# A change to a kernel

A Trainium2 kernel in Tile for eight cores. Each change is traced through the code before it is run; then its result is given, and at the end why.

## The inputs

From the reference program:

~~~python
kernel_name = 'mk_sandwich_d1_jaxref_r4_2ba063'
~~~

The reference program's inputs, by name, type and shape, before any split over the cores:

~~~text
L0_attn_x: bfloat16 [16, 512, 256]
L0_attn_wq: bfloat16 [256, 256]
L0_attn_w_down: bfloat16 [256, 128]
L0_attn_wk_up: bfloat16 [128, 256]
L0_attn_wv_up: bfloat16 [128, 256]
L0_attn_wo: bfloat16 [256, 256]
L0_ffn_w1_w: bfloat16 [1024, 256]
L0_ffn_w1_s: bfloat16 [1024]
L0_ffn_w2_w: bfloat16 [1024, 256]
L0_ffn_w2_s: bfloat16 [1024]
L0_ffn_h1_w: bfloat16 [1024, 1024]
L0_ffn_h1_s: bfloat16 [1024]
L0_ffn_h2_w: bfloat16 [1024, 1024]
L0_ffn_h2_s: bfloat16 [1024]
L0_ffn_w3_w: bfloat16 [256, 1024]
L0_ffn_w3_s: bfloat16 [256]
~~~

## The kernel

This version passes the check below. Lines that stand in the diff are not repeated here, as marked.

~~~python
import numpy as np
import ml_dtypes
from concourse import mybir
import concourse.bass as bass
from concourse.masks import make_identity
AF = mybir.ActivationFunctionType
ALU = mybir.AluOpType
# ... lines 8 to 13 stand in the diff
def rope_tables():
    inv = 1.0 / 10000.0 ** (np.arange(0, 16, 2, dtype=np.float32) / 16)
    ang = np.outer(np.arange(512, dtype=np.float32), inv)
    f = np.arange(128)
    cos = np.cos(ang)[:, (f % 16) // 2].T
    sin = np.sin(ang)[:, (f % 16) // 2].T * np.where(f % 2 == 0, -1.0, 1.0)[:, None]
    return np.stack([cos, sin], axis=1).astype(np.float32).astype(ml_dtypes.bfloat16)
def kernel(tc, ins, outs):
    nc = tc.nc
    out = outs[0]
    from contextlib import ExitStack
    with ExitStack() as st:
        cst = st.enter_context(tc.tile_pool(name="cst", bufs=1))
        wk = st.enter_context(tc.tile_pool(name="wk", bufs=2))
        psS = st.enter_context(tc.tile_pool(name="psS", bufs=1, space=bass.MemoryType.PSUM))
        psO = st.enter_context(tc.tile_pool(name="psO", bufs=1, space=bass.MemoryType.PSUM))
# ... lines 30 to 67 stand in the diff
            return t
# ... lines 69 to 296 stand in the diff
~~~

## The check

Each version is built for the chip and then run in the instruction-level simulator with its race detector on. The run must end, and the outputs must be finite and agree with the reference within bounds. A version can fail by a data race, a semaphore race, a deadlock, NaN or inf, wrong values, a read of memory that it has not written, or a refusal by the build. The simulator fills memory that was never written with NaN and refuses most reads of bytes that still belong to an earlier tile. Tile gives a tile its slot at its first write; tiles of one tag take their slots in the order in which the code first writes them, while other ready work may be reordered; a deadlock over slots is found when the kernel is built. The race detector takes semaphore waits and drains, with what follows from them, as order. Queue order serves between TensorE's matmuls and transposes, except in the row-tile case below; on another engine it does not order a compute instruction's write after an earlier compute instruction's read, whatever the distance. It also counts as data races, when nothing orders them, two engines on one PSUM bank and 32-partition quadrant, reads included; two matmuls from different row tiles of one tiling mode into one bank and quadrant; and two Pool instructions in which different Q7 cores both read or both write the same 16 partitions, the cores being counted from each operand's start partition. A wait on an engine's compute instruction covers its earlier compute instructions. Most reads of SBUF or PSUM bytes last written under another tensor's name are refused, padding included.

## Change 1, to the kernel above

~~~diff
--- before.py
+++ after.py
@@ -8,6 +8,7 @@
 BF = mybir.dt.bfloat16
 F32 = mybir.dt.float32
 EPS = 1e-5
+SYNC = mybir.DependencyInfo(mybir.DependencyClass.Sync, mybir.DependencyReason.DATA)
 NOSYNC = mybir.DependencyInfo(mybir.DependencyClass.NoSync, mybir.DependencyReason.DATA)
 def input_shard_spec():
     return {"L0_attn_x": (("core_a", "core_b", "hbm"), None, None)}
@@ -30,38 +31,68 @@
         psM = st.enter_context(tc.tile_pool(name="psM", bufs=3, space=bass.MemoryType.PSUM))
         def mm(name="mm"):
             return psM.tile([128, 512], F32, name=name, tag="mm")
-        x = [cst.tile([128, 4, 256], BF, name=f"x{b}") for b in range(2)]
+        ident = cst.tile([128, 128], BF, name="ident")
+        make_identity(nc, ident[:])
+        mhalf = cst.tile([128, 4], F32, name="mhalf")
+        nc.vector.memset(mhalf[:], -0.5)
+        epst = cst.tile([128, 1], F32, name="epst")
+        nc.vector.memset(epst[:], EPS)
+        vp = [cst.tile([128, 4, 16, 32], BF, name=f"vp{b}") for b in range(2)]
+        for b in range(2):
+            nc.vector.memset(vp[b][:], 0.0)
+        onesp = cst.tile([128, 8, 32], BF, name="onesp")
+        nc.vector.memset(onesp[:], 0.0)
+        for r in range(8):
+            nc.vector.memset(onesp[:, r, r:32:8], 1.0)
+        mL = cst.tile([128, 128], BF, name="mL")
+        nc.vector.memset(mL[:, 0:64], 0.0)
+        nc.vector.memset(mL[:, 64:128], 1.0)
+        mR = cst.tile([128, 64], BF, name="mR")
+        nc.vector.memset(mR[:], -1e30)
+        nc.scalar.preload_act_table(AF.Sqrt)
+        x = [[cst.tile([128, 2, 256], BF, name=f"x{b}{q}") for q in range(2)] for b in range(2)]
         xin = ins["L0_attn_x"]
         for b in range(2):
-            nc.sync.dma_start(out=x[b][:], in_=xin[b, :, :].rearrange("(t p) f -> p t f", p=128))
+            for q in range(2):
+                nc.sync.dma_start(out=x[b][q][:], in_=xin[b, 256 * q:256 * q + 256, :].rearrange("(t p) f -> p t f", p=128))
+        wd = cst.tile([128, 2, 128], BF, name="wd")
+        nc.scalar.dma_start(out=wd[:], in_=ins["L0_attn_w_down"][:, :].rearrange("(c p) o -> p c o", p=128))
         wq = cst.tile([128, 2, 256], BF, name="wq")
         nc.scalar.dma_start(out=wq[:], in_=ins["L0_attn_wq"][:, :].rearrange("(c p) o -> p c o", p=128))
-        wd = cst.tile([128, 2, 128], BF, name="wd")
-        nc.scalar.dma_start(out=wd[:], in_=ins["L0_attn_w_down"][:, :].rearrange("(c p) o -> p c o", p=128))
         wku = cst.tile([128, 256], BF, name="wku")
         nc.scalar.dma_start(out=wku[:], in_=ins["L0_attn_wk_up"][:, :])
-        wvu = cst.tile([128, 256], BF, name="wvu")
-        nc.scalar.dma_start(out=wvu[:], in_=ins["L0_attn_wv_up"][:, :])
         rt = cst.tile([128, 2, 512], BF, name="rt")
         rtab = nc.inline_tensor(rope_tables(), name="rope_tab")
         nc.scalar.dma_start(out=rt[:], in_=rtab[:, :, :])
+        wvu = cst.tile([128, 256], BF, name="wvu")
+        nc.scalar.dma_start(out=wvu[:], in_=ins["L0_attn_wv_up"][:, :])
+        sel = cst.tile([128, 4, 128], BF, name="sel")
+        r_, c_ = np.arange(128)[:, None], np.arange(128)[None, :]
+        stab = np.stack([(r_ == 32 * (c_ // 32) + 4 * ((c_ // 16) % 2) + blk) for blk in range(4)], axis=1)
+        stab = nc.inline_tensor(stab.astype(np.float32).astype(ml_dtypes.bfloat16), name="sel_tab")
+        nc.scalar.dma_start(out=sel[:], in_=stab[:, :, :])
+        par = cst.tile([128, 2], F32, name="par")
+        ptab = nc.inline_tensor(
+            np.stack([((np.arange(128) // 16) % 2 == e).astype(np.float32) for e in (0, 1)], axis=1), name="par_tab")
+        nc.scalar.dma_start(out=par[:], in_=ptab[:, :])
         wo = cst.tile([128, 2, 256], BF, name="wo")
         nc.scalar.dma_start(out=wo[:], in_=ins["L0_attn_wo"][:, :].rearrange("(c p) o -> p c o", p=128))
         def bcast(name, n):
             t = cst.tile([128, n], BF, name=name + "_b")
-            nc.gpsimd.dma_start(out=t[:], in_=ins[name][:].unsqueeze(0).broadcast_to([128, n]))
+            nc.sync.dma_start(out=t[:], in_=ins[name][:].unsqueeze(0).broadcast_to([128, n]))
             return t
-        def perpart(name):
-            tb = cst.tile([128, 8], BF, name=name + "_pb")
-            nc.gpsimd.dma_start(out=tb[:], in_=ins[name][:].rearrange("(m p) -> p m", p=128), allow_slow_non_contiguous=True)
-            t = cst.tile([128, 8], F32, name=name + "_p")
-            nc.gpsimd.tensor_copy(t[:], tb[:])
-            return t
-        s1b = bcast("L0_ffn_w1_s", 1024)
-        s2b = bcast("L0_ffn_w2_s", 1024)
-        s3b = bcast("L0_ffn_w3_s", 256)
-        h1s = perpart("L0_ffn_h1_s")
-        h2s = perpart("L0_ffn_h2_s")
+        srow = cst.tile([32, 128], BF, name="srow")
+        for i, nm in enumerate(("w1", "w2", "h1", "h2")):
+            nc.scalar.dma_start(out=srow[8 * i:8 * i + 8, :], in_=ins[f"L0_ffn_{nm}_s"][:].rearrange("(m p) -> m p", p=128))
+        scol = cst.tile([128, 32], F32, name="scol")
+        hs1 = cst.tile([128, 8], F32, name="hs1")
+        cs12 = cst.tile([128, 8], F32, name="cs12")
+        def scales():
+            pt = psM.tile([128, 32], BF, name="pt", tag="mm")
+            nc.tensor.transpose(pt[:], srow[:], ident[0:32, 0:32])
+            nc.vector.tensor_copy(scol[:], pt[:])
+            nc.vector.tensor_scalar(hs1[:], scol[:, 0:8], 0.5, None, op0=ALU.mult)
+            nc.vector.tensor_tensor(cs12[:], hs1[:], scol[:, 8:16], op=ALU.mult)
         def loadT(name, ci, o):
             t = cst.tile([128, ci, o], BF, name=name + "T")
             nc.sync.dma_start_transpose(t[:], ins[name][:, :])
@@ -69,228 +100,420 @@
         w1r = loadT("L0_ffn_w1_w", 2, 1024)
         w2r = loadT("L0_ffn_w2_w", 2, 1024)
         h1T = loadT("L0_ffn_h1_w", 8, 1024)
+        s3b = bcast("L0_ffn_w3_s", 256)
         h2T = loadT("L0_ffn_h2_w", 8, 1024)
         w3r = loadT("L0_ffn_w3_w", 8, 256)
-        ident = cst.tile([128, 128], BF, name="ident")
-        make_identity(nc, ident[:])
-        mhalf = cst.tile([128, 4], F32, name="mhalf")
-        nc.vector.memset(mhalf[:], -0.5)
-        par = cst.tile([128, 2], F32, name="par")
-        ptab = nc.inline_tensor(
-            np.stack([((np.arange(128) // 16) % 2 == e).astype(np.float32) for e in (0, 1)], axis=1), name="par_tab")
-        nc.scalar.dma_start(out=par[:], in_=ptab[:, :])
-        onesp = cst.tile([128, 2, 32], BF, name="onesp")
-        nc.gpsimd.memset(onesp[:], 0.0)
-        nc.gpsimd.memset(onesp[:, 0, 0:16], 1.0)
-        nc.gpsimd.memset(onesp[:, 1, 16:32], 1.0)
-        w1T = cst.tile([128, 2, 1024], BF, name="w1T")
-        w2T = cst.tile([128, 2, 1024], BF, name="w2T")
-        w3T = cst.tile([128, 8, 256], BF, name="w3T")
-        def fold():
-            for c in range(2):
-                nc.gpsimd.tensor_tensor(w1T[:, c, :], w1r[:, c, :], s1b[:], op=ALU.mult)
-                nc.gpsimd.tensor_tensor(w2T[:, c, :], w2r[:, c, :], s2b[:], op=ALU.mult)
-            nc.gpsimd.tensor_tensor(w3T[:], w3r[:], s3b[:].unsqueeze(1).broadcast_to([128, 8, 256]), op=ALU.mult)
-        def ln_stats(srcs, n):
-            stt = wk.tile([128, n, 6], F32, name="stt", tag=f"stt{n}", bufs=4)
-            mv = wk.tile([128, n, 2], F32, name="mv", tag=f"mv{n}", bufs=4)
-            rs = wk.tile([128, n], F32, name="rs", tag=f"rs{n}", bufs=4)
-            for i, s in enumerate(srcs):
-                nc.vector.bn_stats(stt[:, i, :], s)
-            for i in range(n):
-                nc.vector.bn_aggr(mv[:, i, :], stt[:, i, :])
-            nc.vector.tensor_scalar(rs[:], mv[:, :, 1], EPS, None, op0=ALU.add)
-            nc.gpsimd.tensor_tensor(rs[:], rs[:], mhalf[:, 0:n], op=ALU.pow)
-            return mv, rs
-        xnT = [cst.tile([128, 2, 512], BF, name=f"xnT{b}") for b in range(2)]
-        qT = [cst.tile([128, 2, 512], BF, name=f"qT{b}") for b in range(2)]
-        kT = [cst.tile([128, 2, 2, 512], BF, name=f"kT{b}") for b in range(2)]
-        latT = [cst.tile([128, 512], BF, name=f"latT{b}") for b in range(2)]
-        vp = [cst.tile([128, 4, 16, 32], BF, name=f"vp{b}") for b in range(2)]
-        for b in range(2):
-            nc.gpsimd.memset(vp[b][:], 0.0)
+        h1s, h2s = scol[:, 16:24], scol[:, 24:32]
+        w1T, w2T, w3T = w1r, w2r, w3r
+        def fold3():
+            for c in range(8):
+                nc.gpsimd.tensor_tensor(w3T[:, c, :], w3r[:, c, :], s3b[:], op=ALU.mult)
+        class Op:
+            __slots__ = ("eng", "cost", "fn", "deps", "acq", "rel", "prio", "fin", "seq", "at")
+        ops = []
+        def op(eng, cost, fn, deps=(), acq=(), rel=(), prio=0, at=0):
+            o = Op()
+            o.eng, o.cost, o.fn, o.deps, o.acq, o.rel, o.prio, o.fin, o.seq, o.at = eng, cost, fn, list(deps), list(acq), list(rel), prio, None, len(ops), at
+            ops.append(o)
+            return o
+        POOLS = {"mm": 3, "S": 1, "po": 1, "P": 3}
+        def schedule():
+            free = {"PE": 0, "ACT": 0, "DVE": 0, "POOL": 0}
+            relt = {p: [] for p in POOLS}
+            held = {}
+            pending = list(ops)
+            done = set()
+            while pending:
+                cands = {}
+                for o in pending:
+                    if any(d.fin is None for d in o.deps):
+                        continue
+                    t = max(free[o.eng], o.at)
+                    for d in o.deps:
+                        t = max(t, d.fin + (60 if d.eng == o.eng else 170))
+                    ok = True
+                    need = {}
+                    for p in o.acq:
+                        k = len(relt[p]) + need.get(p, 0)
+                        need[p] = need.get(p, 0) + 1
+                        if k >= POOLS[p]:
+                            r = relt[p][k - POOLS[p]] if k - POOLS[p] < len(relt[p]) else None
+                            if r is None:
+                                ok = False
+                                break
+                            t = max(t, r + 170)
+                    if ok:
+                        cands.setdefault(o.eng, []).append((t, o))
+                assert cands, [(o.eng, o.seq) for o in pending][:5]
+                best = None
+                for e, l in cands.items():
+                    t0 = min(t for t, _ in l)
+                    pick = min(((o.prio, o.seq, t, o) for t, o in l if t <= t0 + 80), key=lambda z: z[:3])
+                    if best is None or pick[2] < best[0]:
+                        best = (pick[2], pick[3])
+                t, o = best
+                o.fin = t + o.cost
+                free[o.eng] = o.fin
+                held[o] = []
+                for p in o.acq:
+                    held[o].append((p, len(relt[p])))
+                    relt[p].append(None)
+                for r in o.rel:
+                    for p, k in held[r]:
+                        relt[p][k] = o.fin
+                pending.remove(o)
+                o.fn()
+        W512 = 263
+        def stats_ops(key, srcs, deps, prio, psum=False, pre=None):
+            n = len(srcs)
+            d = {}
+            def f():
+                if pre:
+                    pre()
+                stt = wk.tile([128, n, 6], F32, name="stt", tag=f"stt{n}", bufs=4)
+                d["mv"] = wk.tile([128, n, 2], F32, name="mv", tag=f"mv{n}", bufs=4)
+                d["rs"] = wk.tile([128, n], F32, name="rs", tag=f"rs{n}", bufs=4)
+                for i, s_ in enumerate(srcs):
+                    nc.vector.bn_stats(stt[:, i, :], s_())
+                for i in range(n):
+                    nc.vector.bn_aggr(d["mv"][:, i, :], stt[:, i, :])
+                nc.vector.tensor_scalar(d["rs"][:], d["mv"][:, :, 1], EPS, None, op0=ALU.add)
+            def g():
+                nc.gpsimd.tensor_tensor(d["rs"][:], d["rs"][:], mhalf[:, 0:n], op=ALU.pow)
+            o1 = op("DVE", 470 * n + 130, f, deps, prio=prio)
+            o2 = op("POOL", 700, g, [o1], prio=prio)
+            return d, o2
+        def apply_ln(d, i, dst, src):
+            nc.vector.tensor_scalar(dst, src, d["mv"][:, i, 0:1], d["rs"][:, i:i + 1], op0=ALU.subtract, op1=ALU.mult)
+        wqs = cst.tile([128, 2, 256], BF, name="wqs")
+        wkus = cst.tile([128, 256], BF, name="wkus")
+        def swapped():
+            v = lambda t, i: t.rearrange("p (n two) -> p n two", two=2)[:, :, i]
+            for i in range(2):
+                for c in range(2):
+                    nc.gpsimd.tensor_copy(v(wqs[:, c, :], i), v(wq[:, c, :], 1 - i))
+                nc.gpsimd.tensor_copy(v(wkus[:], i), v(wku[:], 1 - i))
+        SUBS = [(0, 0), (1, 0), (0, 1), (1, 1)]
+        xnT = {s_: cst.tile([128, 2, 256], BF, name=f"xnT{s_[0]}{s_[1]}") for s_ in SUBS}
+        qT = {s_: cst.tile([128, 2, 256], BF, name=f"qT{s_[0]}{s_[1]}") for s_ in SUBS}
+        kT = {s_: cst.tile([128, 2, 2, 256], BF, name=f"kT{s_[0]}{s_[1]}") for s_ in SUBS}
+        latT = {s_: cst.tile([128, 256], BF, name=f"latT{s_[0]}{s_[1]}") for s_ in SUBS}
         x2 = cst.tile([128, 8, 256], F32, name="x2")
-        swap = [i ^ 1 for i in range(32)]
-        def proj(b):
-            mv, rs = ln_stats([x[b][:, t, :] for t in range(4)], 4)
-            for t in range(4):
-                xn = wk.tile([128, 256], BF, name="xn", bufs=4)
-                nc.vector.tensor_scalar(xn[:], x[b][:, t, :], mv[:, t, 0:1], rs[:, t:t + 1], op0=ALU.subtract, op1=ALU.mult)
-                pt = psM.tile([128, 2, 128], BF, name="pt", tag="mm")
+        x2T = [cst.tile([128, 2, 512], BF, name=f"x2T{c}") for c in range(2)]
+        where = {(0, 0): (0, 0), (1, 0): (0, 256), (0, 1): (1, 0), (1, 1): (1, 256)}
+        def proj(s_, prio, first=False):
+            b, q = s_
+            xs = x[b][q]
+            xn = []
+            at = {(0, 0): 2700, (1, 0): 3500, (0, 1): 4000, (1, 1): 4500}[s_]
+            if first:
+                d = {}
+                def st():
+                    stt = wk.tile([128, 2, 6], F32, name="stt", tag="stt2", bufs=4)
+                    d["mv"] = wk.tile([128, 2, 2], F32, name="mv", tag="mv2", bufs=4)
+                    d["rs"] = wk.tile([128, 2], F32, name="rs", tag="rs2", bufs=4)
+                    for t in range(2):
+                        nc.vector.bn_stats(stt[:, t, :], xs[:, t, :])
+                    for t in range(2):
+                        nc.vector.bn_aggr(d["mv"][:, t, :], stt[:, t, :])
+                def sq():
+                    nc.scalar.activation(d["rs"][:], d["mv"][:, :, 1], AF.Sqrt, bias=epst[:])
+                    nc.scalar.preload_act_table(AF.Exp)
+                a0 = op("DVE", 850, st, prio=prio, at=at)
+                a1 = op("ACT", 200, sq, [a0], prio=prio)
+                pre = lambda: nc.vector.reciprocal(d["rs"][:], d["rs"][:])
+            else:
+                d, a1 = stats_ops(None, [lambda t=t: xs[:, t, :] for t in range(2)], [op("POOL", 0, lambda: None, prio=prio, at=at)], prio)
+                pre = lambda: None
+            def ap():
+                pre()
+                for t in range(2):
+                    xt = wk.tile([128, 256], BF, name="xn", bufs=8)
+                    apply_ln(d, t, xt[:], xs[:, t, :])
+                    xn.append(xt)
+            a2 = op("DVE", 600, ap, [a1], prio=prio)
+            T = {}
+            def tr():
+                T["pt"] = psM.tile([128, 2, 256], BF, name="pt", tag="mm")
+                for t in range(2):
+                    for c in range(2):
+                        nc.tensor.transpose(T["pt"][:, c, 128 * t:128 * t + 128], xn[t][:, 128 * c:128 * c + 128], ident[:])
+            a3 = op("PE", 280, tr, [a2], acq=["mm"], prio=prio)
+            a4 = op("DVE", 340, lambda: nc.vector.tensor_copy(xnT[s_][:], T["pt"][:]), [a3], rel=[a3], prio=prio)
+            xT = xnT[s_]
+            def lat():
+                T["lat"] = mm()
                 for c in range(2):
-                    nc.tensor.transpose(pt[:, c, :], xn[:, 128 * c:128 * c + 128], ident[:])
-                nc.vector.tensor_copy(xnT[b][:, :, 128 * t:128 * t + 128], pt[:])
-            def rope(ps, dsts):
-                raw = wk.tile([128, 512], BF, name="raw")
-                nc.scalar.copy(raw[:], ps[:])
-                sh = wk.tile([128, 512], BF, name="sh")
-                nc.vector.stream_shuffle(sh[:], raw[:], swap)
-                a = wk.tile([128, 512], BF, name="ra")
-                nc.vector.tensor_tensor(a[:], raw[:], rt[:, 0, :], op=ALU.mult)
-                c = wk.tile([128, 512], BF, name="rc")
-                nc.vector.tensor_tensor(c[:], sh[:], rt[:, 1, :], op=ALU.mult)
-                return a, c
-            ps = mm()
-            for c in range(2):
-                nc.tensor.matmul(ps[:], lhsT=wd[:, c, :], rhs=xnT[b][:, c, :], start=(c == 0), stop=(c == 1))
-            nc.vector.tensor_copy(latT[b][:], ps[:])
+                    nc.tensor.matmul(T["lat"][:, 0:256], lhsT=wd[:, c, :], rhs=xT[:, c, :], start=(c == 0), stop=(c == 1))
+            a5 = op("PE", 270, lat, [a4], acq=["mm"], prio=prio)
+            a6 = op("DVE", 340, lambda: nc.vector.tensor_copy(latT[s_][:], T["lat"][:, 0:256]), [a5], rel=[a5], prio=prio)
+            def qk(dst_name, Ws, rhs):
+                T[dst_name] = []
+                for W in Ws:
+                    ps = mm()
+                    T[dst_name].append(ps)
+                    n = len(rhs())
+                    for g in range(2):
+                        for c, r_ in enumerate(rhs()):
+                            lw = W[:, c, 128 * g:128 * g + 128] if n == 2 else W[:, 128 * g:128 * g + 128]
+                            nc.tensor.matmul(ps[:, 256 * g:256 * g + 256], lhsT=lw, rhs=r_, start=(c == 0), stop=(c == n - 1))
+            def rope(dst_name, dst):
+                tok = slice(256 * q, 256 * q + 256)
+                cosb, sinb = [rt[:, i, tok].unsqueeze(1).broadcast_to([128, 2, 256]) for i in range(2)]
+                v = lambda t: t[:].rearrange("p (a b) -> p a b", a=2)
+                ps, ps2 = T[dst_name]
+                sh = wk.tile([128, 2, 256], BF, name="sh")
+                a = wk.tile([128, 2, 256], BF, name="ra")
+                nc.vector.tensor_tensor(a[:], v(ps), cosb, op=ALU.mult)
+                nc.vector.tensor_tensor(sh[:], v(ps2), sinb, op=ALU.mult)
+                nc.vector.tensor_tensor(dst[:], a[:], sh[:], op=ALU.add)
+            k1 = op("PE", 540, lambda: qk("k", (wku, wkus), lambda: [latT[s_][:]]), [a6], acq=["mm", "mm"], prio=prio)
+            def kf():
+                kr = wk.tile([128, 2, 256], BF, name="kr")
+                rope("k", kr)
+                T["kr"] = kr
+            k2 = op("DVE", 1560, kf, [k1], rel=[k1], prio=prio)
+            def km():
+                for e in range(2):
+                    nc.vector.tensor_scalar(kT[s_][:, e, :, :], T["kr"][:], par[:, e:e + 1], None, op0=ALU.mult)
+            k3 = op("DVE", 540, km, [k2], prio=prio)
+            q1 = op("PE", 1060, lambda: qk("q", (wq, wqs), lambda: [xT[:, c, :] for c in range(2)]), [a4], acq=["mm", "mm"], prio=prio)
+            q2 = op("DVE", 1560, lambda: rope("q", qT[s_]), [q1], rel=[q1], prio=prio)
+            def v():
+                T["v"] = mm()
+                for t2 in range(2):
+                    nc.tensor.matmul(T["v"][:, 256 * t2:256 * t2 + 256], lhsT=latT[s_][:, 128 * t2:128 * t2 + 128], rhs=wvu[:], start=True, stop=True)
+            def ve():
+                src = T["v"][:].rearrange("p (n e d) -> p n e d", e=2, d=16)
+                for e in range(2):
+                    dst = vp[b][:, 2 * q:2 * q + 2, :, 16 * e:16 * e + 16].rearrange("p t (n e) d -> p (t n) e d", e=2)[:, :, e, :]
+                    nc.vector.tensor_copy(dst, src[:, :, e, :])
+            v1 = op("PE", 270, v, [a6], acq=["mm"], prio=prio)
+            v2 = op("DVE", 680, ve, [v1], rel=[v1], prio=prio + 0.1)
+            return {"q": q2, "k": k3, "v": v2}
+        last_exp = [None]
+        def attn(s_, pr, prio):
+            b, qb = s_
+            T = {}
+            outs_ = []
             for g in range(2):
-                ps = mm()
-                for c in range(2):
-                    nc.tensor.matmul(ps[:], lhsT=wq[:, c, 128 * g:128 * g + 128], rhs=xnT[b][:, c, :], start=(c == 0), stop=(c == 1))
-                a, c_ = rope(ps, None)
-                nc.vector.tensor_tensor(qT[b][:, g, :], a[:], c_[:], op=ALU.add)
-                ps = mm()
-                nc.tensor.matmul(ps[:], lhsT=wku[:, 128 * g:128 * g + 128], rhs=latT[b][:], start=True, stop=True)
-                a, c_ = rope(ps, None)
-                kr = wk.tile([128, 512], BF, name="kr")
-                nc.vector.tensor_tensor(kr[:], a[:], c_[:], op=ALU.add)
-                for e in range(2):
-                    nc.vector.tensor_scalar(kT[b][:, g, e, :], kr[:], par[:, e:e + 1], None, op0=ALU.mult)
-            for h in range(2):
-                ps = mm()
-                for t2 in range(2):
-                    t = 2 * h + t2
-                    nc.tensor.matmul(ps[:, 256 * t2:256 * t2 + 256], lhsT=latT[b][:, 128 * t:128 * t + 128], rhs=wvu[:], start=True, stop=True)
-                src = ps[:].rearrange("p (t n e d) -> p t n e d", t=2, e=2, d=16)
-                for e in range(2):
-                    for t2 in range(2):
-                        dst = vp[b][:, 2 * h + t2, :, 16 * e:16 * e + 16].rearrange("p (n e) d -> p n e d", e=2)[:, :, e, :]
-                        nc.vector.tensor_copy(dst, src[:, t2, :, e, :])
-        def attn(b, qb, first_dep=None):
-            oT = wk.tile([128, 2, 256], BF, name="oT")
-            last = None
-            q0 = 256 * qb
-            nkt = 2 * qb + 2
-            firstexp = None
-            for g in range(2):
-                po = psO.tile([128, 2, 256], F32, name="po")
-                nmm = 0
+                first_av, prev = None, None
                 for e in range(2):
                     for kp in range(qb + 1):
-                        S = psS.tile([128, 4, 512], F32, name="S")
-                        P = wk.tile([128, 4, 512], BF, name="P", bufs=3)
                         diag = kp == qb
                         w = 384 if diag else 512
+                        key = (g, e, kp)
+                        def S(g=g, e=e, kp=kp, diag=diag, key=key):
+                            Sp = psS.tile([128, 4, 512], F32, name="S")
+                            T["S", key] = Sp
+                            for i in range(2):
+                                c0 = 128 if (diag and i == 1) else 0
+                                for j in range(4):
+                                    r = slice(32 * j, 32 * j + 32)
+                                    nc.tensor.matmul(Sp[:, j, 256 * i:256 * i + 256 - c0],
+                                                     lhsT=kT[b, kp][r, e, g, 128 * i:128 * i + 128],
+                                                     rhs=qT[b, qb][r, g, c0:256], start=(i == 0 or not diag), stop=not diag, skip_group_check=True)
+                                if diag:
+                                    for j in range(4):
+                                        r = slice(32 * j, 32 * j + 32)
+                                        nc.tensor.matmul(Sp[:, j, 256 * i:256 * i + 64], lhsT=mL[r, :], rhs=mR[r, :], start=False, stop=(i == 1), skip_group_check=True)
+                        def E(key=key, w=w):
+                            P = wk.tile([128, 4, 512], BF, name="P", bufs=3)
+                            T["P", key] = P
+                            nc.scalar.activation(P[:, :, 0:w], T["S", key][:, :, 0:w], AF.Exp, scale=0.25)
+                        def A(g=g, e=e, kp=kp, diag=diag, key=key):
+                            P = T["P", key]
+                            if e == 0 and kp == 0:
+                                T["po", g] = psO.tile([128, 512], F32, name="po")
+                            po = T["po", g]
+                            for i in range(2):
+                                kt = 2 * kp + i
+                                c0 = 128 if (diag and i == 1) else 0
+                                for j in range(4):
+                                    nc.tensor.matmul(po[32 * j:32 * j + 32, c0:256], lhsT=vp[b][:, kt, 8 * g + 2 * j + e, :], rhs=P[:, j, 256 * i:256 * i + 256 - c0],
+                                                     start=(e == 0 and kp == 0 and i == 0), stop=(e == 1 and diag and i == 1), skip_group_check=True)
+                                for blk in range(c0 // 64, 4):
+                                    o0 = 256 * i + 64 * blk - c0
+                                    for j in range(4):
+                                        nc.tensor.matmul(po[32 * j:32 * j + 32, 256:320], lhsT=onesp[:, 4 * e + blk, :], rhs=P[:, j, o0:o0 + 64],
+                                                         start=False, stop=(e == 1 and diag and i == 1 and blk == 3), skip_group_check=True)
+                        deps = [pr[b, kp]["k"], pr[s_]["q"]] + ([last_exp[0]] if last_exp[0] else [])
+                        s1 = op("PE", 260 if diag else 300, S, [d for d in deps], acq=["S"], prio=prio)
+                        e1 = op("ACT", 1340 if diag else 1770, E, [s1], acq=["P"], rel=[s1], prio=prio)
+                        a1 = op("PE", 420 if diag else 600, A, [e1, pr[b, kp]["v"]] + ([prev] if prev else []), acq=(["po"] if first_av is None else []), rel=[e1], prio=prio + 0.05)
+                        if first_av is None:
+                            first_av = a1
+                        prev = a1
+                        outs_.append(e1)
+                def rec(g=g):
+                    T["rec", g] = wk.tile([128, 64], BF, name="rec")
+                    with nc.allow_low_precision("softmax denominators"):
+                        nc.vector.reciprocal(T["rec", g][:], T["po", g][:, 256:320])
+                def sl(g=g):
+                    T["bc", g] = mm("bc")
+                    for blk in range(4):
+                        nc.tensor.matmul(T["bc", g][:, 64 * blk:64 * blk + 64], lhsT=sel[:, blk, :], rhs=T["rec", g][:], start=True, stop=True)
+                def nm(g=g):
+                    if "oT" not in T:
+                        T["oT"] = wk.tile([128, 2, 256], BF, name="oT")
+                    bcs = wk.tile([128, 256], BF, name="bcs")
+                    nc.vector.tensor_copy(bcs[:], T["bc", g][:, 0:256])
+                    nc.vector.tensor_tensor(T["oT"][:, g, :], T["po", g][:, 0:256], bcs[:], op=ALU.mult)
+                r1 = op("DVE", 470, rec, [prev], prio=prio)
+                r2 = op("PE", 170, sl, [r1], acq=["mm"], prio=prio)
+                T["n", g] = op("DVE", 720, nm, [r2], rel=[r2, first_av], prio=prio)
+            T0 = 4 * b + 2 * qb
+            o_prio = prio + 0.02
+            def wo_():
+                T["y"] = mm()
+                for t in range(2):
+                    for g in range(2):
+                        nc.tensor.matmul(T["y"][:, 256 * t:256 * t + 256], lhsT=T["oT"][:, g, 128 * t:128 * t + 128], rhs=wo[:, g, :], start=(g == 0), stop=(g == 1))
+            w1 = op("PE", 540, wo_, [T["n", 0], T["n", 1]], acq=["mm"], prio=o_prio)
+            d1, p1 = stats_ops(None, [lambda t=t: T["y"][:, 256 * t:256 * t + 256] for t in range(2)], [w1], o_prio)
+            def res():
+                for t in range(2):
+                    y = wk.tile([128, 256], F32, name="y")
+                    apply_ln(d1, t, y[:], T["y"][:, 256 * t:256 * t + 256])
+                    nc.vector.tensor_tensor(x2[:, T0 + t, :], y[:], x[b][qb][:, t, :], op=ALU.add)
+            r3 = op("DVE", 1600, res, [p1], rel=[w1], prio=o_prio)
+            d2, p2 = stats_ops(None, [lambda t=t: x2[:, T0 + t, :] for t in range(2)], [r3], o_prio)
+            def ap2():
+                T["xn2"] = []
+                for t in range(2):
+                    xn = wk.tile([128, 256], BF, name="xn2", bufs=4)
+                    apply_ln(d2, t, xn[:], x2[:, T0 + t, :])
+                    T["xn2"].append(xn)
+            r4 = op("DVE", 680, ap2, [p2], prio=o_prio)
+            def tr():
+                T["pt"] = psM.tile([128, 2, 256], BF, name="pt", tag="mm")
+                for t in range(2):
+                    for c in range(2):
+                        nc.tensor.transpose(T["pt"][:, c, 128 * t:128 * t + 128], T["xn2"][t][:, 128 * c:128 * c + 128], ident[:])
+            r5 = op("PE", 280, tr, [r4], acq=["mm"], prio=o_prio)
+            ch, off = where[s_]
+            r6 = op("DVE", 340, lambda: nc.vector.tensor_copy(x2T[ch][:, :, off:off + 256], T["pt"][:]), [r5], rel=[r5], prio=o_prio)
+            return {"exp": outs_, "x2T": r6}
+        H = {}
+        def htile(ch, nm):
+            if (ch, nm) not in H:
+                tag = {"h0": f"hx{ch}", "h2": f"hx{ch}", "h1": "hy", "pre0": "hz", "pre1": "hz"}[nm]
+                H[ch, nm] = wk.tile([128, 8, 512], BF, name=f"{nm}_{ch}", tag=tag, bufs=1)
+            return H[ch, nm]
+        def f1(s_, dep, prio):
+            ch, off = where[s_]
+            res = []
+            for mp in range(4):
+                T = {}
+                def p(mp=mp, T=T):
+                    T["A"], T["B"] = mm("A"), mm("B")
+                    for dst, W in ((T["A"], w1T), (T["B"], w2T)):
                         for i in range(2):
-                            kt = 2 * kp + i
-                            c0 = 128 if (diag and i == 1) else 0
-                            n = 256 - c0
-                            for j in range(4):
-                                r = slice(32 * j, 32 * j + 32)
-                                nc.tensor.matmul(S[:, j, 256 * i:256 * i + n],
-                                                 lhsT=kT[b][r, g, e, 128 * kt:128 * kt + 128],
-                                                 rhs=qT[b][r, g, q0 + c0:q0 + 256], start=True, stop=True)
-                        last = nc.scalar.activation(P[:, :, 0:w], S[:, :, 0:w], AF.Exp, scale=0.25)
-                        if firstexp is None:
-                            firstexp = last
-                            if first_dep is not None:
-                                tc.add_manual_dep(last.ins, first_dep.ins.name, NOSYNC, reason="act table order")
-                        if diag:
-                            nc.gpsimd.memset(P[64:128, :, 0:64], 0.0)
-                            nc.gpsimd.memset(P[64:128, :, 256:320], 0.0)
-                        for i in range(2):
-                            kt = 2 * kp + i
-                            c0 = 128 if (diag and i == 1) else 0
-                            n = 256 - c0
-                            for od in range(2):
-                                for j in range(4):
-                                    h = 8 * g + 2 * j + e
-                                    lw = vp[b][:, kt, h, :] if od == 0 else onesp[:, e, :]
-                                    nc.tensor.matmul(po[32 * j:32 * j + 32, od, c0:256], lhsT=lw, rhs=P[:, j, 256 * i:256 * i + n],
-                                                     start=(e == 0 and kp == 0 and i == 0 and od == 0),
-                                                     stop=(e == 1 and diag and i == 1 and od == 1), skip_group_check=True)
-                rec = wk.tile([128, 256], F32, name="rec")
-                nc.vector.reciprocal(rec[:], po[:, 1, :])
-                nc.vector.tensor_tensor(oT[:, g, :], po[:, 0, :], rec[:], op=ALU.mult)
-            return oT, last
-        def post(b, qb, oT):
-            ps = mm()
-            for t in range(2):
-                for g in range(2):
-                    nc.tensor.matmul(ps[:, 256 * t:256 * t + 256], lhsT=oT[:, g, 128 * t:128 * t + 128], rhs=wo[:, g, :], start=(g == 0), stop=(g == 1))
-            mv, rs = ln_stats([ps[:, 256 * t:256 * t + 256] for t in range(2)], 2)
-            T0 = 4 * b + 2 * qb
-            for t in range(2):
-                y = wk.tile([128, 256], F32, name="y")
-                nc.vector.tensor_scalar(y[:], ps[:, 256 * t:256 * t + 256], mv[:, t, 0:1], rs[:, t:t + 1], op0=ALU.subtract, op1=ALU.mult)
-                nc.gpsimd.tensor_tensor(x2[:, T0 + t, :], y[:], x[b][:, 2 * qb + t, :], op=ALU.add)
-            mv, rs = ln_stats([x2[:, T0 + t, :] for t in range(2)], 2)
-            xT = wk.tile([128, 2, 256], BF, name="x2T")
-            for t in range(2):
-                xn = wk.tile([128, 256], BF, name="xn2")
-                nc.vector.tensor_scalar(xn[:], x2[:, T0 + t, :], mv[:, t, 0:1], rs[:, t:t + 1], op0=ALU.subtract, op1=ALU.mult)
-                pt = psM.tile([128, 2, 128], BF, name="pt", tag="mm")
-                for c in range(2):
-                    nc.tensor.transpose(pt[:, c, :], xn[:, 128 * c:128 * c + 128], ident[:])
-                nc.vector.tensor_copy(xT[:, :, 128 * t:128 * t + 128], pt[:])
-            return xT
-        def ffn1(xT):
-            h = wk.tile([128, 8, 256], BF, name="hA")
-            for mp in range(4):
-                A = mm("A")
-                B = mm("B")
-                for dst, W in ((A, w1T), (B, w2T)):
+                            m = 2 * mp + i
+                            for c in range(2):
+                                nc.tensor.matmul(dst[:, 256 * i:256 * i + 256], lhsT=W[:, c, 128 * m:128 * m + 128], rhs=x2T[ch][:, c, off:off + 256], start=(c == 0), stop=(c == 1))
+                def th(mp=mp, T=T):
+                    T["t"] = wk.tile([128, 512], BF, name="tanh")
                     for i in range(2):
                         m = 2 * mp + i
-                        for c in range(2):
-                            nc.tensor.matmul(dst[:, 256 * i:256 * i + 256], lhsT=W[:, c, 128 * m:128 * m + 128], rhs=xT[:, c, :], start=(c == 0), stop=(c == 1))
-                t = wk.tile([128, 512], BF, name="tanh")
-                nc.scalar.activation(t[:], A[:], AF.Tanh, scale=0.5)
-                u = wk.tile([128, 512], BF, name="u")
-                nc.vector.scalar_tensor_tensor(u[:], t[:], 1.0, A[:], op0=ALU.add, op1=ALU.mult)
-                nc.vector.scalar_tensor_tensor(h[:, 2 * mp:2 * mp + 2, :].rearrange("p a b -> p (a b)"), u[:], 0.5, B[:], op0=ALU.mult, op1=ALU.mult)
-            return h
-        def ffn2(h, first_dep):
-            last = None
-            for li, (W, s) in enumerate(((h1T, h1s), (h2T, h2s))):
-                h_new = wk.tile([128, 8, 256], BF, name=f"hB{li}")
-                for mp in range(4):
-                    A = mm("A")
+                        nc.scalar.activation(T["t"][:, 256 * i:256 * i + 256], T["A"][:, 256 * i:256 * i + 256], AF.Tanh, scale=hs1[:, m:m + 1])
+                def v(mp=mp, T=T):
+                    u = wk.tile([128, 512], BF, name="u")
+                    nc.vector.scalar_tensor_tensor(u[:], T["t"][:], 1.0, T["A"][:], op0=ALU.add, op1=ALU.mult)
                     for i in range(2):
                         m = 2 * mp + i
-                        for c in range(8):
-                            nc.tensor.matmul(A[:, 256 * i:256 * i + 256], lhsT=W[:, c, 128 * m:128 * m + 128], rhs=h[:, c, :], start=(c == 0), stop=(c == 7))
-                    for i in range(2):
-                        m = 2 * mp + i
-                        last = nc.scalar.activation(h_new[:, m, :], A[:, 256 * i:256 * i + 256], AF.Gelu, scale=s[:, m:m + 1])
-                        if first_dep is not None:
-                            tc.add_manual_dep(last.ins, first_dep.ins.name, NOSYNC, reason="act table order")
-                            first_dep = None
-                h = h_new
-            return h, last
-        def ffn3(b, qb, h):
+                        nc.vector.scalar_tensor_tensor(htile(ch, "h0")[:, m, off:off + 256], u[:, 256 * i:256 * i + 256], cs12[:, m:m + 1], T["B"][:, 256 * i:256 * i + 256], op0=ALU.mult, op1=ALU.mult)
+                a = op("PE", 1060, p, [dep], acq=["mm", "mm"], prio=prio)
+                t = op("ACT", 720, th, [a], prio=prio)
+                res.append(op("DVE", 1360, v, [t], rel=[a], prio=prio))
+            return res
+        def hmm(ch, li, m, deps, prio):
+            T = {}
+            W = (h1T, h2T)[li]
+            def p():
+                T["A"] = mm("A")
+                h = htile(ch, f"h{li}")
+                for c in range(8):
+                    nc.tensor.matmul(T["A"][:], lhsT=W[:, c, 128 * m:128 * m + 128], rhs=h[:, c, :], start=(c == 0), stop=(c == 7))
+            return T, op("PE", 8 * W512, p, deps, acq=["mm"], prio=prio, at=30000)
+        def hu(ch, li, deps, prio, evac):
+            res = []
+            s = (h1s, h2s)[li]
+            for m in range(8):
+                T, a = hmm(ch, li, m, deps, prio)
+                if evac:
+                    def f(m=m, T=T):
+                        nc.vector.tensor_scalar(htile(ch, f"pre{li}")[:, m, :], T["A"][:], s[:, m:m + 1], None, op0=ALU.mult)
+                    res.append(op("DVE", 610, f, [a], rel=[a], prio=prio))
+                else:
+                    def f(m=m, T=T):
+                        nc.scalar.activation(htile(ch, f"h{li + 1}")[:, m, :], T["A"][:], AF.Gelu, scale=s[:, m:m + 1])
+                    res.append(op("ACT", 580, f, [a], rel=[a], prio=prio))
+            return res
+        def gelu_pre(ch, li, deps, prio):
+            def f(k):
+                nc.scalar.activation(htile(ch, f"h{li + 1}")[:, 4 * k:4 * k + 4, :], htile(ch, f"pre{li}")[:, 4 * k:4 * k + 4, :], AF.Gelu)
+            a = op("ACT", 3060, lambda: f(0), deps, prio=prio)
+            b = op("ACT", 1780, lambda: f(1), [a], prio=prio)
+            return [a, b]
+        fin_prev = [None]
+        def fin(s_, deps, prio):
+            b, qb = s_
+            ch, off = where[s_]
             T0 = 4 * b + 2 * qb
-            ps = mm()
-            for t in range(2):
+            T = {}
+            def p(t):
+                if t == 0:
+                    T["ps"] = mm()
+                h = htile(ch, "h2")
                 for c in range(8):
-                    nc.tensor.matmul(ps[:, 256 * t:256 * t + 256], lhsT=h[:, c, 128 * t:128 * t + 128], rhs=w3T[:, c, :], start=(c == 0), stop=(c == 7))
-            mv, rs = ln_stats([ps[:, 256 * t:256 * t + 256] for t in range(2)], 2)
-            o = wk.tile([128, 2, 256], BF, name="o")
-            for t in range(2):
-                y = wk.tile([128, 256], F32, name="y")
-                nc.vector.tensor_scalar(y[:], ps[:, 256 * t:256 * t + 256], mv[:, t, 0:1], rs[:, t:t + 1], op0=ALU.subtract, op1=ALU.mult)
-                nc.vector.tensor_tensor(o[:, t, :], y[:], x2[:, T0 + t, :], op=ALU.add)
-            every = wk.tile([128, 8, 512], BF, name="every")
-            with tc.collective(replica_groups=[list(range(8))], shared_outs=[every[:]], sems=1) as cc:
-                (recv,) = cc.sems
-                inc = cc.remote_dma_broadcast_einops(every[:], o[:].rearrange("p t f -> p (t f)"), remote_sem=recv, repeat="R p f -> S p R f")
-                cc.wait_inc(recv, 16, acquire=[every[:]])
-            ov = out[:, :, :].rearrange("(r b) (q t p) f -> b q t p r f", b=2, q=2, t=2)
-            for t in range(2):
-                eng = nc.sync if t == 0 else nc.scalar
-                eng.dma_start(out=ov[b, qb, t], in_=every[:].rearrange("p r (t f) -> p t r f", t=2)[:, t])
-        proj(0)
-        fold()
-        chunks = [(0, 0), (0, 1), (1, 0), (1, 1)]
-        oT, lastexp = attn(0, 0)
-        lastg = None
-        for ci, (b, qb) in enumerate(chunks):
-            xT = post(b, qb, oT)
-            if ci == 0:
-                proj(1)
-            if ci + 1 < 4:
-                oT, lastexp = attn(*chunks[ci + 1], first_dep=lastg)
-            h = ffn1(xT)
-            h, lastg = ffn2(h, lastexp)
-            ffn3(b, qb, h)
+                    nc.tensor.matmul(T["ps"][:, 256 * t:256 * t + 256], lhsT=h[:, c, off + 128 * t:off + 128 * t + 128], rhs=w3T[:, c, :], start=(c == 0), stop=(c == 7))
+            a0 = op("PE", 1060, lambda: p(0), deps + ([fin_prev[0]] if fin_prev[0] else []), acq=["mm"], prio=prio)
+            a1 = op("PE", 1060, lambda: p(1), [a0], prio=prio)
+            d0, s0 = stats_ops(None, [lambda: T["ps"][:, 0:256]], [a0], prio)
+            d1, s1 = stats_ops(None, [lambda: T["ps"][:, 256:512]], [a1], prio)
+            def send():
+                every = wk.tile([128, 8, 512], BF, name="every", bufs=2)
+                with tc.collective(replica_groups=[list(range(8))], shared_outs=[every[:]], sems=1) as cc:
+                    (recv,) = cc.sems
+                    o = wk.tile([128, 2, 256], BF, name="o")
+                    for t, d in ((0, d0), (1, d1)):
+                        y = wk.tile([128, 256], F32, name="y")
+                        apply_ln(d, 0, y[:], T["ps"][:, 256 * t:256 * t + 256])
+                        nc.vector.tensor_tensor(o[:, t, :], y[:], x2[:, T0 + t, :], op=ALU.add)
+                    cc.remote_dma_broadcast_einops(every[:], o[:].rearrange("p t f -> p (t f)"), remote_sem=recv, repeat="R p f -> S p R f")
+                    cc.wait_inc(recv, 16, acquire=[every[:]])
+                ov = out[:, :, :].rearrange("(r b) (q t p) f -> b q t p r f", b=2, q=2, t=2)
+                for t in range(2):
+                    nc.sync.dma_start(out=ov[b, qb, t], in_=every[:].rearrange("p r (t f) -> p t r f", t=2)[:, t])
+            fin_prev[0] = op("DVE", 1600, send, [s0, s1], rel=[a0], prio=prio)
+        sw = op("POOL", 1, swapped, prio=-1)
+        pr = {}
+        pr[0, 0] = proj((0, 0), 0, first=True)
+        pr[1, 0] = proj((1, 0), 2)
+        pr[0, 1] = proj((0, 1), 4)
+        pr[1, 1] = proj((1, 1), 6)
+        sc = op("PE", 100, scales, [pr[0, 0]["v"]], acq=["mm"], prio=9)
+        sc2 = op("DVE", 300, lambda: None, [sc], rel=[sc], prio=9)
+        op("POOL", 4500, fold3, [pr[1, 1]["q"]], prio=50, at=28000)
+        at_ = {}
+        at_[0, 0] = attn((0, 0), pr, 1)
+        at_[1, 0] = attn((1, 0), pr, 3)
+        at_[0, 1] = attn((0, 1), pr, 5)
+        fa = f1((0, 0), at_[0, 0]["x2T"], 20) + f1((1, 0), at_[1, 0]["x2T"], 21)
+        pa = hu(0, 0, fa, 22, True)
+        G = gelu_pre(0, 0, pa + [at_[0, 1]["exp"][-1]], 4)
+        last_exp[0] = G[-1]
+        at_[1, 1] = attn((1, 1), pr, 7)
+        ha = hu(0, 1, G, 24, True)
+        fb = f1((0, 1), at_[0, 1]["x2T"], 23) + f1((1, 1), at_[1, 1]["x2T"], 23)
+        G2 = gelu_pre(0, 1, ha + [at_[1, 1]["exp"][-1]], 23)
+        hb = hu(1, 0, fb + ha, 25, False)
+        fin((0, 0), G2, 26)
+        fin((1, 0), G2, 26)
+        hb2 = hu(1, 1, hb, 27, False)
+        fin((0, 1), hb2, 28)
+        fin((1, 1), hb2, 28)
+        ET = mybir.EngineType
+        with tc.manual_schedule(engines={ET.PE, ET.Activation, ET.DVE, ET.Pool}):
+            schedule()
~~~

### Trace

1. The diff, in order.
- `SYNC` is added and never used.
- Constants `ident`, `mhalf`, `epst`, `vp`, `onesp` [128,8,32], `mL` and `mR` move to the front, with memsets on VectorE.
- `x` splits into [128,2,256] quarters.
- New tables `sel`, `par` and `srow` arrive by DMA; `scales()` fills `scol`, `hs1`, `cs12`.
- The `w1T`/`w2T` folds go; `w3T` is scaled in place by `fold3`.
- `Op`/`schedule()` emits the registered ops under `manual_schedule`. Modelled pools are mm 3, S 1, po 1, P 3.
- `proj` uses swapped weights `wqs`/`wkus` in place of the shuffle.
- `attn` masks by matmul and packs denominators into `po[:,256:320]`.
- FFN tiles use tags `hx0`, `hx1`, `hy`, `hz`; `fin` splits its statistics and the send.

2. PSUM space. S is [128,4,512] F32, four banks; po is one bank; mm is three. The sum is eight of eight. The bf16 `pt` [128,2,256] is 1 KiB and fits an mm slot. In SBUF, four 8 KiB FFN tags stand against the removed folded weights (12 KiB) and `hA`/`hB` (24 KiB), which is no growth.

3. Do S accumulation bits survive the mask? For the diagonal, bank j, i=0: `start=(i == 0 or not diag)` clears the bank and writes 0:256. The mask with start False then adds at 0:64. For i=1, c0=128: columns 256:384 have clear bits, so start False overwrites; the mask adds at 256:320. `mL` selects keys 64..127, and K=32 gives about -3.2e31, finite; exp of a quarter of that is 0. Off the diagonal, i=1's start clears bits that nobody accumulates on later. Row tile j writes only bank j, mask included, so different row tiles never share a bank. Exp reads `0:384`, all written. Closed.

4. Does `po` start correctly? The four j matmuls with e=0, kp=0, i=0 have start True, each on its own quadrant, and cover 0:256. The denominators start False: the bits at 256:320 are clear, so the first write overwrites and later ones add. The Trainium skill's PSUM page says that a first matmul clears the whole bank on its quadrants and that later ones go by the bits. Stationary `onesp[:,4*e+blk,:]` has ones at columns r, r+8, r+16, r+24, so row 32j+4e+blk receives its own block's sum and all 32 rows become nonzero by the end. For diagonal i=1, blk is 2 and 3, with o0=256 and 320, inside the 384 written columns of P. `sel` takes row 32*(c//32)+4*((c//16)%2)+blk, which is the same row. The reciprocal has no zero; bf16 output is under `allow_low_precision`. Closed.

5. Swapped weights: column i takes column i^1, so the projected partition f equals the old shuffled value; the sine table with its signs is unchanged. `qk` writes `256*g` columns, `qT` is [g,256], `kT` is [e,g,256], and S indexes `kT[b, kp][r, e, g, ...]`. They agree. `rope` reads one PSUM input per instruction. `ve` merges (t n): steps 512 and 64 with n=8 merge cleanly, and the source n=16 matches.

6. Scales. `srow` rows 8i+m transpose to `scol` columns 8i+m. Tanh uses 0.5·s1, then `cs12` = 0.5·s1·s2 multiplies (tanh+1)·A·B. This matches the old folding. Who writes `hs1` before `th` reads it? No listed dependency joins them. `sc` needs one mm slot and `pr[0,0]["v"]`; every f1 matmul needs two slots and a later `x2T`. Its time is therefore never later than f1's, and its prio 9 beats 20 in `pick`. It is emitted first, so Tile sees the write first.

7. `fold3` against `fin` is also unlinked. It is eligible at 28000 on POOL, whose other work is 700 ns pieces. `fin` follows G2, after `hu` stages that begin at 30000 and cost 8·8·263 ≈ 16.8 µs each on PE. `schedule` emits the engine pick with the least time, so `fold3` precedes it by tens of microseconds. `swapped` is eligible at 0 and goes first.

8. Slot deadlock on mm: `relt[p][k - POOLS[p]]` must be filled, which happens only once the releasing op is emitted. The tile three places earlier thus has its accessors already in the queues. Can holders wait on further mm? `r2` is released by `nm`, `w1` by `res`, f1's pair by `v`; none needs another mm slot. Closed.

9. Could P and po starve each other at `assert cands`? That could come about with three P tiles held by one attention while another, with P still to come, holds po. Lower-numbered prio attention starts earlier because its projections do, so such an inversion looks unlikely; the exact schedule cannot be fully run on paper. It remains a residual risk.

10. Unmodelled tags. `rs2`/`mv2`/`stt2` have four slots. The four projections take one each, and attention takes one at a time. The fifth tile can take the slot that the first's `ap` frees, prio 0, long emitted; the eighth can take the one that proj (1,1)'s `ap` frees, and that `ap` wants no PSUM and fits an early VectorE gap. `xn` has eight slots for eight tiles. `rec` is serialised by po, `tanh` by the mm pair. `mv1`/`rs1` are serialised by `fin_prev`.

11. FFN tags. `hz`: pre1 is written in `ha`, whose matmuls depend on both G halves that read pre0. `hy`: h1_1 is written in `hb`, which depends on `ha`. `hx0`: h2_0 follows `ha`, after every read of h0_0. `hx1`: h2_1 follows all of `hb`. Each reuse follows the last read in emission order.

12. Bank sharing in `fin`: VectorE reads `ps[:, 0:256]` while TensorE writes 256:512 of one bank. They are one tile, and Tile serialises two engines on one bank. The second half's start clears bits after the first half has finished, so no sum is lost.

13. `send`: `o` is now computed inside the collective, and the broadcast reads it afterwards; `wait_inc` acquires `every`, then the stores read it. Core order is identical on all eight. The first LN uses Sqrt with `epst`, then reciprocal, giving the same rs. All VectorE operands start at partition 0. All GpSimd operands are SBUF.

14. Weighing. No certain fault emerged. The riskiest access is the denominators sharing `po`'s bank, closed by the start flag confined to `e == 0 and kp == 0 and i == 0`. The remainder is a slot cycle or a build refusal in the hand schedule. The forecast is a pass.

Verdict before the run: it passes the check (chance of passing: 75 in 100).

### Result

The version passed the check.

## Why change 1 passed

A near version was refused by the build:

~~~text
ValueError: Not enough space for pool "wk" with 116.125 kb per partition, max_allocated=0 in MemoryType.SB. There was 111.6875 kb per partition left
Pool allocated at kernel.py:35
~~~

From that version to this one:

~~~diff
--- before.py
+++ after.py
@@ -398,5 +398,6 @@
         def htile(ch, nm):
             if (ch, nm) not in H:
-                H[ch, nm] = wk.tile([128, 8, 512], BF, name=f"{nm}_{ch}", bufs=1)
+                tag = {"h0": f"hx{ch}", "h2": f"hx{ch}", "h1": "hy", "pre0": "hz", "pre1": "hz"}[nm]
+                H[ch, nm] = wk.tile([128, 8, 512], BF, name=f"{nm}_{ch}", tag=tag, bufs=1)
             return H[ch, nm]
         def f1(s_, dep, prio):
@@ -508,5 +509,5 @@
         fb = f1((0, 1), at_[0, 1]["x2T"], 23) + f1((1, 1), at_[1, 1]["x2T"], 23)
         G2 = gelu_pre(0, 1, ha + [at_[1, 1]["exp"][-1]], 23)
-        hb = hu(1, 0, fb, 25, False)
+        hb = hu(1, 0, fb + ha, 25, False)
         fin((0, 0), G2, 26)
         fin((1, 0), G2, 26)
~~~

The place that could most easily have broken is SBUF space in pool `wk`, and the line that keeps it is `tag = {"h0": f"hx{ch}", ... "h1": "hy", "pre0": "hz", "pre1": "hz"}[nm]`. The rule is the pool's: each tag reserves its own `bufs` slots.

The near version gave `htile` no tag, so each name kept its own slot: `h0`, `h1`, `h2` for two chunks plus `pre0_0` and `pre1_0`. That is eight of 8 KiB, 64 KiB. The other `wk` tags add 52.125 KiB, which makes the message's 116.125, against 111.6875 left: 4.4375 KiB too much. With four tags the FFN tiles take 32 KiB and `wk` takes 84.125.

Sharing a slot is sound if the last read of the old tile is emitted before the first write of the new one. `hx0` and `hz` have that through `G` and `ha`, and `hx1` through `hb`. For `hy`, `h1_1` replaces `h1_0`, which `ha`'s matmuls read. `hb = hu(1, 0, fb + ha, 25, False)` supplies the order, since `schedule()` emits no op before its `deps`. `fb` alone does not include `ha`; that mix with the tags was not run.

On a chip. No chip run of this version is shown, and a pass in the simulator leaves that open.

The trace in hindsight. The forecast was right. Step 11 decided most of it: its four tag chains recount correctly, `hy` through `ha` included. Step 2 compared only FFN tags (32 KiB) with removed buffers (12 and 24 KiB) and never totalled `wk`, where the near version failed by 4.4375 KiB. Step 14 then called the `po` bank the riskiest access and left a slot cycle or a build refusal in the hand schedule as the remainder; it did not name SBUF space.

Step 1 is false in "`epst`", "`mL` and `mR` move to the front": those three are new tiles. It is also false in calling `par` a new table: the version before already loads `par` from `par_tab`, and the change only moves it.

Step 10 rested partly on a guessed schedule, as in "fits an early VectorE gap". Step 9 left a P and po cycle open; the pass shows that `assert cands` did not fire and that Tile found no slot deadlock.

To carry over. When large tiles in a nearly full SBUF pool are given shared tags under a hand-ordered schedule, total the pool per tag, and for each shared slot check that a listed dependency emits the old tile's last read before the new tile's first write.
